# A change to a kernel

A Trainium2 kernel in raw Bass. Each change is traced through the code before it is run; then its result is given, and at the end why.

## The inputs

From the reference program:

~~~python
kernel_name = 'mk_prb_d1_jaxref_r4_f3f054'
_drawn_inputs = setup_inputs
def setup_inputs(seed: int=0):
    np.random.seed(seed)
    _w = jnp.asarray
    def _L0_attn_setup():
        import jax, jax.numpy as jnp
        import numpy as np
        LN_EPS = 1e-05
        def _phi(x):
            return jax.nn.elu(x) + 1.0
        key = jax.random.key(seed)
        ks = jax.random.split(key, 5)
        B, N, D = (4, 2048, 256)
        s = 1.0 / np.sqrt(D)
        return {'H': jax.random.normal(ks[0], (B, N, D), dtype=jnp.float32), 'W_qkv': jax.random.normal(ks[1], (3 * D, D), dtype=jnp.float32) * s, 'b_qkv': jax.random.normal(ks[2], (3 * D,), dtype=jnp.float32) * 0.01, 'W_proj': jax.random.normal(ks[3], (D, D), dtype=jnp.float32) * s, 'b_proj': jax.random.normal(ks[4], (D,), dtype=jnp.float32) * 0.01, 'gamma': jnp.ones((D,), dtype=jnp.float32), 'beta': jnp.zeros((D,), dtype=jnp.float32)}
    _L0_attn_in = _L0_attn_setup()
    def _L0_ffn_setup():
        import jax, jax.numpy as jnp
        import numpy as np
        D_IN, D_HID = (256, 1024)
        def _ternary(key, shape):
            return jax.random.randint(key, shape, -1, 2).astype(jnp.float32)
        def _tlin(x, w, s):
            return jnp.einsum('bsi,oi->bso', x, w) * s
        key = jax.random.key(seed)
        ks = jax.random.split(key, 12)
        inv = lambda fan: 1.0 / np.sqrt(fan).astype(np.float32)
        return {'x': jax.random.normal(ks[0], (4, 512, D_IN), dtype=jnp.float32), 'w1_w': _ternary(ks[1], (D_HID, D_IN)), 'w1_s': jax.random.uniform(ks[2], (D_HID,), dtype=jnp.float32) * inv(D_IN), 'w2_w': _ternary(ks[3], (D_HID, D_IN)), 'w2_s': jax.random.uniform(ks[4], (D_HID,), dtype=jnp.float32) * inv(D_IN), 'h1_w': _ternary(ks[5], (D_HID, D_HID)), 'h1_s': jax.random.uniform(ks[6], (D_HID,), dtype=jnp.float32) * inv(D_HID), 'h2_w': _ternary(ks[7], (D_HID, D_HID)), 'h2_s': jax.random.uniform(ks[8], (D_HID,), dtype=jnp.float32) * inv(D_HID), 'w3_w': _ternary(ks[9], (D_IN, D_HID)), 'w3_s': jax.random.uniform(ks[10], (D_IN,), dtype=jnp.float32) * inv(D_HID)}
    _L0_ffn_in = _L0_ffn_setup()
    _d = {'L0_attn_H': _L0_attn_in['H'], 'L0_attn_W_qkv': _L0_attn_in['W_qkv'], 'L0_attn_b_qkv': _L0_attn_in['b_qkv'], 'L0_attn_W_proj': _L0_attn_in['W_proj'], 'L0_attn_b_proj': _L0_attn_in['b_proj'], 'L0_attn_gamma': _L0_attn_in['gamma'], 'L0_attn_beta': _L0_attn_in['beta'], 'L0_ffn_w1_w': _L0_ffn_in['w1_w'], 'L0_ffn_w1_s': _L0_ffn_in['w1_s'], 'L0_ffn_w2_w': _L0_ffn_in['w2_w'], 'L0_ffn_w2_s': _L0_ffn_in['w2_s'], 'L0_ffn_h1_w': _L0_ffn_in['h1_w'], 'L0_ffn_h1_s': _L0_ffn_in['h1_s'], 'L0_ffn_h2_w': _L0_ffn_in['h2_w'], 'L0_ffn_h2_s': _L0_ffn_in['h2_s'], 'L0_ffn_w3_w': _L0_ffn_in['w3_w'], 'L0_ffn_w3_s': _L0_ffn_in['w3_s']}
    _x0 = _d['L0_attn_H']
    _d['L0_attn_H'] = jax.random.normal(jax.random.fold_in(jax.random.key(seed), 1), (16, 512, 256), dtype=_x0.dtype)
    del _x0
    return _d
def setup_inputs(seed=0):
    import zlib
    import numpy as np
    out = dict(_drawn_inputs(seed))
    spreads = {'L0_attn_gamma': (1.0, 0.2), 'L0_attn_beta': (0.0, 0.1)}
    factors = {}
    for name, (base, spread) in spreads.items():
        noise = np.random.default_rng([zlib.crc32(name.encode()), seed]).standard_normal(out[name].shape)
        drawn = base * np.exp(spread * noise) if base else spread * noise
        out[name] = jnp.asarray(drawn.astype(out[name].dtype))
    for name, factor in factors.items():
        out[name] = (out[name] * factor).astype(out[name].dtype)
    return out
~~~

## The kernel

This version passes the check below. Parts that the changes do not touch are left out, as marked.

~~~python
import concourse.bass as bass
from concourse import mybir
F32 = mybir.dt.float32
# ... lines 4 to 9 stand in the diff
P = 128
B, N, D = 16, 512, 256
HID = 1024
HEADS = 16
TC = N // P
# ... lines 15 to 20 stand in the diff
W_UP = W_GATE + DC * HID
W_OUT = W_UP + DC * HID
HK = HC // 2
HT = N // 2
BLOCK_COLS = HK * 2 * P
SETS = 4
A11, A12, A21, A22 = range(4)
PRODUCTS = 7
# ... lines 29 to 31 left out
RING_PARTS = ((0, 1), (1, 2), (3, 2), (5, 2))
# ... lines 33 to 39 left out
PLAIN_BANK = ({"C11": 4, "C12": 5, "C21": 0, "C22": 1}, {"C11": 2, "C12": 3, "C21": 4, "C22": 5},
              {"C11": 0, "C12": 1, "C21": 2, "C22": 3}, {"C11": 4, "C12": 5, "C21": 1, "C22": 2})
PLAIN_PLACE = ({A11: 0, A21: 1, A12: 2, A22: 3}, {A11: 4, A21: 5, A12: 6, A22: 0},
# ... lines 43 to 48 left out
PLAIN_HI = ("G0B11", "G0B12", "G0B2", "G1B11", "G1B12", "G1B2", "H0B11", "H0B12", "H0B21", "H0B22", "H1B11", "H1B12",
            "H1B21", "H1B22", "O0C11", "O0C12", "O0C21", "O0C22", "O1C11", "O1C12", "O1C21", "O1C22")
PLAIN_LO = ("G0B11", "G0B12", "G1B11", "G1B12", "G0B21", "G1B21", "G0B22", "G1B22", "H0B11", "H0B12", "H0B21",
# ... lines 52 to 66 left out
OUT_BANKS = (4, 0)
SLOTS = 7
A_SLOT = {"B11": 0, "T1": 1, "T3": 2, "B21": 3, "B22": 4, "T2": 5, "T4": 6}
H_SLOT = {"B11": 0, "T2": 1, "T3": 2, "B22": 3, "B21": 4, "T1": 5, "T4": 6}
# ... lines 71 to 74 left out
V_COLS = 4 * HC + DC
# ... lines 76 to 82 left out
CHECK_COLS = (BLOCKS_PER_TILE + GATE_PER_TILE + OUT_PER_TILE) // CHECKS
# ... lines 84 to 97 left out
KW = P + HH
HI = ("G0B11", "G0T1", "G0B2", "G0T2", "G0T4", "G1B11", "G0T3", "G1T1", "G1T2", "G1B2", "G1T3", "G1T4", "H0B11",
      "H0T2", "H0B22", "H0B21", "H0T1", "H1B11", "H1T1", "H0T3", "H1T2", "H1T3", "H1B21", "H1T4", "H0T4", "H1B22",
      "O0C11", "O0C12", "O0C22", "O0C21", "O1C22", "O1C12", "O1C11", "O1C21")
LO = ("G0B11", "G0T1", "G0T2", "G1B11", "G1T1", "G0T3", "G1T2", "G1T3", "G0B21", "G1B21", "G0T4", "G1T4", "G0B22",
# ... lines 103 to 107 left out
class Count:
    def __init__(self, sem, per, credit=0, unit=1):
        self.sem, self.per, self.credit, self.unit = sem, per, credit, unit
    def at(self, t, n):
        return t * (self.per * self.unit) + (self.credit + n + 1) * self.unit
class Named(Count):
    def __init__(self, sem, names, first=1):
        super().__init__(sem, len(names), -first * len(names))
# ... lines 116 to 118 left out
def block_kernel(nc, H, w_ffn, w_attn, vecs, rows, consts, out):
# ... lines 120 to 122 left out
    blocks_dram = nc.dram_tensor("weight_blocks", (P, SETS * (PRODUCTS + 1) * BLOCK_COLS), F32, kind="Internal").ap()
    top = [-(-nc.sbuf_base // 64) * 64]
    def sb(name, shape, dtype=F32, at=None):
# ... lines 126 to 131 stand in the diff
        return nc.alloc_sbuf_tensor_at(name, shape, dtype, offset=at)
# ... lines 133 to 141 stand in the diff
    vec = sb("vectors", [P, V_COLS])
    const = sb("constants", [P, 2 * P + HEADS // DC])
    ones = sb("ones", [P, 1])
    xnT_at = top[0]
    xnT = sb("xnT", [P, DC, 2, N], F32R)
    warm = sb("warm_up_zeros", [P, N], at=xnT_at)
    pair_bytes = 2 * SLOTS * 2 * HT * 4
    o_bytes = 2 * 4 * 2 * HT * 4
# ... lines 150 to 161 stand in the diff
    r_tmp = sb("relu_tmp", [P, DC * N], at=hb_at + zkv_bytes + tmp_bytes)
    q = sb("q", [P, DC, N], at=hb_at + zkv_bytes + 2 * tmp_bytes)
    kvb = sb("kv_by_head", [P, DC, KW], at=hb_at + zkv_bytes + 3 * tmp_bytes)
    assert zkv_bytes + 3 * tmp_bytes + kvb_bytes <= pair_bytes
    wqkv_raw = sb("wqkv_raw", [P, DC, 3 * D], at=ha_at)
# ... lines 167 to 172 stand in the diff
    scratch = sb("partial_sums", [P, 3, N])
    raw = sb("raw_weights", [P, CHECK_COLS], U32)
    low = sb("low_bits", [P, CHECK_COLS], U32)
    assert top[0] - z_at >= 4 * BLOCK_COLS * 4
    sums = sb("weight_sums", [P, 4, HK, 2 * P], at=z_at)
# ... lines 178 to 196 left out
    ps = nc.alloc_psum_tensor("ps", [P, 8, N], F32)
    ident, heads_mask, own_head = const[:, 0:P], const[:, P:2 * P], const[:, 2 * P:]
    o_norm, o_swap = e_tmp, r_tmp
    def gate_bank(o, j):
        return ps[:, 2 * (GATE_ORDER.index(o) % GATE_PAIRS) + j, :]
    def att_bank(step):
        return ps[:, 2 * GATE_PAIRS + step % 2, :]
# ... lines 204 to 209 left out
    def operands(group):
        buf, pair, slot = {"G0": (ha, 0, A_SLOT), "G1": (ha, 1, A_SLOT),
                           "H0": (hb, 0, H_SLOT), "H1": (ha, 0, H_SLOT)}[group]
        return buf[:, 2 * pair:2 * pair + 2], slot
    def values(group):
        buf, pair, slot = {"G0": (ha_values, 0, A_SLOT), "G1": (ha_values, 1, A_SLOT),
                           "H0": (hb_values, 0, H_SLOT), "H1": (ha_values, 0, H_SLOT)}[group]
        return buf[:, 2 * pair:2 * pair + 2], slot
    def hi_part(group, block):
        buf, slot = operands(group)
        return buf[:, :, slot[block], 0, :]
# ... lines 221 to 226 stand in the diff
    def sem(name):
        return nc.alloc_semaphore(name)
# ... lines 229 to 231 left out
    s_vec = sem("vectors_loaded")
# ... lines 233 to 242 left out
    exact_set = Count(sem("exact_weight_set_loaded"), 4, unit=16)
    exact_sum = Count(sem("exact_weight_sum_made"), 4)
# ... lines 245 to 250 stand in the diff
    s_first_one = sem("first_rstd_plus_one_made")
    s_xn_half = sem("first_xn_second_half_made")
    s_hi_w = sem("wqkv_hi_made")
    s_wq = sem("wq_parts_made")
    s_wkv = sem("wkv_parts_made")
# ... lines 256 to 278 left out
    plain_hi = Named(sem("plain_hi_made"), PLAIN_HI, 0)
    plain_lo = Named(sem("plain_lo_made"), PLAIN_LO, 0)
    prod = Named(sem("product_ready"), tuple(f"{s}P{i}" for s in range(4) for i in ORDER[s]))
    silu_made = Count(sem("silu_made"), HC)
    first_kept = Count(sem("first_product_kept"), 4, -4)
    gelu = Named(sem("gelu_made"), tuple(f"{s}{c}" for s in range(4) for c in GELUS[s]))
    hi = Named(sem("hi_made"), HI)
    xnT_hi = Count(sem("xnT_hi_made"), DC)
# ... lines 287 to 289 left out
    h_made = Count(sem("gated_value_made"), HC, HC)
    add = Named(sem("products_added"), tuple(f"{s}{c}" for s in range(4) for c in ADDS[s]))
    lo_half = Named(sem("lo_made"), LO)
# ... lines 293 to 298 stand in the diff
    last_read = Count(sem("last_output_first_chunk_read"), 1)
# ... lines 300 to 322 left out
    def bank_read(t, step):
        count, n = {A_T0: (xnT_split, 0), A_T1: (xnT_split, 1), A_Q0: (q_read, 0), A_Q1: (q_read, 1),
# ... lines 325 to 347 left out
    def plain_bank_read(s, c):
# ... lines 349 to 352 left out
        return plain_gelu.after(0, {(1, "C21"): "0C11", (1, "C22"): "0C12", (2, "C11"): "0C21", (2, "C12"): "0C22",
# ... lines 354 to 365 stand in the diff
    def lo_made(t, group, block):
        return lo_half.after(t, group + block)
    def difference_made(t, group, block):
        name = group + block
        return dve_t.after(t, name) if name in DVE_T else pool_t.after(t, name)
# ... lines 371 to 385 left out
    def over_tiles(eng, first, prologue, body, first_body=None):
# ... lines 387 to 406 left out
    def of_ring(buf, g):
        first, count = RING_PARTS[g]
        return buf[:, first:first + count]
    def part_weights(set_, g):
        first, count = RING_PARTS[g]
        at = (set_ * PRODUCTS + first) * BLOCK_COLS
        return blocks_dram[:, at:at + count * BLOCK_COLS].rearrange("p (i j o) -> p i j o", i=count, j=HK)
    def block_place(set_, i, count=1):
        at = (set_ * PRODUCTS + ring_place(i)) * BLOCK_COLS
        return blocks_dram[:, at:at + count * BLOCK_COLS]
    block = nc.Block()
    with block:
# ... lines 419 to 563 left out
                tt(value(group, "T1"), value(group, "B12"), value(group, "B11"), ALU.subtract).then_inc(pool_t.sem, 1)
# ... lines 565 to 567 left out
                tt(value(group, "T2"), value(group, "B22"), value(group, "T1"), ALU.subtract).then_inc(pool_t.sem, 1)
# ... lines 569 to 571 left out
                tt(value(group, "T3"), value(group, "B22"), value(group, "B12"), ALU.subtract).then_inc(pool_t.sem, 1)
# ... lines 573 to 575 left out
                tt(value(group, "T4"), value(group, "B21"), value(group, "T2"), ALU.subtract).then_inc(pool_t.sem, 1)
# ... lines 577 to 677 left out
        def _(pe):
# ... lines 679 to 760 left out
            def run(first, full):
                weights, out_weights, ring_weights = (w_full, w_out_full, ring_full) if full else (w, w_out, ring)
                as_used = (lambda ap: ap.bitcast(F32)) if full else (lambda ap: ap)
                def gate_group(t, o):
# ... lines 765 to 770 stand in the diff
                        pe.wait_ge(out_read.sem, out_read.at(t - 1, 1))
                    elif n >= GATE_PAIRS:
                        pe.wait_ge(h_made.sem, h_made.at(t, n - GATE_PAIRS))
                    for j, base in enumerate((W_GATE, W_UP)):
# ... lines 775 to 782 stand in the diff
                    group = (("G0", "G1") if s < 2 else ("H0", "H1"))[g]
                    firsts = (1, 6, 5) if s % 2 == 0 else (1, 6, 7)
                    lasts = (2, 4, 3)
                    bank = product_bank(s, i)
                    place = ring_place(i)
# ... lines 788 to 791 left out
                    buf, slot = operands(group)
                    for part in range(2):
                        if s % 2 == 0 and part == 0:
                            pe.wait_ge(*hi_made(t, group, block_of_b))
                        elif s % 2 == 0:
                            pe.wait_ge(*lo_made(t, group, block_of_b))
                        for m in range(2):
# ... lines 799 to 809 stand in the diff
                    half_product(t, s, i, 1).then_inc(prod.sem, 1)
                def plain_product(s, n):
                    a, b, c = PLAIN[n]
                    bank = ps[:, PLAIN_BANK[s][c], :]
# ... lines 814 to 816 left out
                    for g, group in enumerate(("G0", "G1") if s < 2 else ("H0", "H1")):
                        parts = plain_operand(group, b)
                        for part in range(2):
                            if s % 2 == 0 and part == 0:
                                pe.wait_ge(*plain_hi.after(0, group + ("B2" if group[0] == "G" and n >= 4 else b)))
                            elif s % 2 == 0:
# ... lines 823 to 830 stand in the diff
                    r.then_inc(plain_prod.sem, 1)
                def plain_out_group(half):
                    n = 1 - half
                    bank = ps[:, OUT_BANKS[half], :]
# ... lines 835 to 840 left out
                    for at, (p, c) in enumerate(((0, c1), (0, c2), (1, c1), (1, c2))):
                        for part in range(2):
                            pe.wait_ge(*(plain_hi, plain_lo)[part].after(0, f"O{p}{c}"))
                            for m in range(2):
                                k = 2 * p + m + (HK if c in ("C21", "C22") else 0)
                                wk = w_out[:, k * D:(k + 1) * D]
# ... lines 847 to 852 left out
                def out_group(t, half):
                    n = 1 - half
                    bank = ps[:, OUT_BANKS[half], :]
# ... lines 856 to 863 left out
                    for at, (p, c) in enumerate(order):
                        for part in range(2):
# ... lines 866 to 869 left out
                            for m in range(2):
                                k = 2 * p + m + (HK if c in ("C21", "C22") else 0)
                                wk = out_weights[:, k * D:(k + 1) * D]
# ... lines 873 to 1035 left out
        def _(act):
# ... lines 1037 to 1039 left out
            act.dma_start(wqkv_raw[:, :, D:], qkv_dram[:, :, D:]).then_inc(s_kv_raw, 16)
            act.dma_start(wproj_raw[:].rearrange("p k n -> p (k n)"), w_attn[:, DC * 3 * D:]).then_inc(s_proj_raw, 16)
            act.wait_ge(s_ones, 1)
            nc.scalar.activation(low_max[:], ones[:], ACT.Identity).then_inc(s_table, 1)
            def silu(t, o):
# ... lines 1045 to 1050 stand in the diff
                if isinstance(t, int) and t == 0:
                    act.wait_ge(s_first_shift, 1)
                else:
                    act.wait_ge(ln1_root.sem, ln1_root.at(t, 1))
                for c in range(chunks):
                    nc.scalar.activation(xn[:, c, :], x[:, c, :], ACT.Identity, scale=rstd[0][:, c:c + 1],
                                         bias=shift[0][:, c:c + 1]).then_inc(xn_made.sem, 1)
            def residual(t):
# ... lines 1059 to 1064 left out
                for c in range(TC):
                    nc.scalar.activation(acc[:, c, :], x[:, c, :], ACT.Identity, scale=rstd_and_one[:, c:c + 1],
                                         bias=shift[0][:, c:c + 1]).then_inc(x_sum.sem, 1)
            def ln2_normalise(t):
                act.wait_ge(ln2_root.sem, ln2_root.at(t, 1))
                for c in range(TC):
                    nc.scalar.activation(pn[:, c, :], pn[:, c, :], ACT.Identity, scale=rstd[1][:, c:c + 1],
# ... lines 1072 to 1087 stand in the diff
                                     ACT.Copy).then_inc(hi.sem, 1)
            def keep_first(t, s):
# ... lines 1090 to 1092 left out
                nc.scalar.activation(scratch[:, 0, :], product_bank(s, 1), ACT.Copy).then_inc(first_kept.sem, 1)
            def gelu_of(t, s, c, more=True):
# ... lines 1095 to 1100 left out
                for m in range(2):
                    o = 2 * (s % 2) + m + (HK if c in ("C21", "C22") else 0)
                    col = (V_HID1 if s < 2 else V_HID2) + o
                    if s < 2:
                        dst = value(f"H{s}", BLOCK_OF[c])[:, m, :]
                    else:
                        dst = hg_values[s - 2][:, m, O_SLOT[c], 1, :]
                    r = nc.scalar.activation(dst, src[:, m * HT:(m + 1) * HT], ACT.Gelu, scale=vec[:, col:col + 1])
# ... lines 1109 to 1115 stand in the diff
                tokens = att_bank(A_Q0 + c).rearrange("p (sg a b) -> p sg a b", sg=16, a=2)
                reorder = lambda tmp: tmp[:, c * N:(c + 1) * N].rearrange("p (sg b a) -> p sg a b", sg=16, a=2)
# ... lines 1118 to 1124 left out
            def rows_hi(t, a0):
                act.wait_ge(att_ready.sem, att_ready.at(t, A_R0 + a0))
                nc.scalar.activation(by_row(0, a0), from_transposed(a0), ACT.Copy).then_inc(ot_hi.sem, 1)
            def prologue(t):
# ... lines 1129 to 1131 left out
                act.wait_ge(s_vec, 16)
# ... lines 1133 to 1136 left out
            def plain_hi_of(group, block):
                hi_half, _, full = plain_operand(group, block)
                if group[0] == "G":
                    o = 2 * int(group[1]) + 1 + (HK if block == "B2" else 0)
# ... lines 1141 to 1153 stand in the diff
                                     ACT.Copy).then_inc(plain_hi.sem, 1)
            def plain_gelu_of(s, c):
# ... lines 1156 to 1158 left out
                for m in range(2):
                    o = 2 * (s % 2) + m + (HK if c in ("C21", "C22") else 0)
# ... lines 1161 to 1290 left out
        def _(dve):
# ... lines 1292 to 1311 left out
            def first_ln1_stats():
                for half in range(2):
# ... lines 1314 to 1323 left out
                    two = slice(2 * half, 2 * half + 2)
                    v.tensor_scalar(vare[0][:, two], mv[0][:, two, 1], EPS, None, ALU.add).then_inc(s_first_var, 1)
            def first_shift(half):
                two = slice(2 * half, 2 * half + 2)
                dve.wait_ge(s_first_rstd, half + 1)
                v.scalar_tensor_tensor(out=shift[0][:, two], in0=mv[0][:, two, 0], scalar=-1.0, in1=rstd[0][:, two],
# ... lines 1330 to 1337 stand in the diff
                v.scalar_tensor_tensor(out=q[:, c, :], in0=e_tmp[:, cols], scalar=1.0, in1=r_tmp[:, cols],
                                       op0=ALU.min, op1=ALU.add).then_inc(q_made.sem, 1)
            def z_step(t, c):
                dve.wait_ge(att_ready.sem, att_ready.at(t, A_C0 + c))
                blocks = lambda ap: ap.rearrange("p (k n) -> p k n", k=2 * DC)
                v.tensor_tensor(zkv[:, c, :, 0:P], blocks(att_bank(A_C0 + c)), blocks(rowv[:, R_BKV:R_BKV + 2 * D]),
# ... lines 1344 to 1350 left out
            def cut_kv(t, h):
                dve.wait_ge(s_const, 16)
                dve.wait_ge(att_ready.sem, att_ready.at(t, A_KV0 + h))
                bank = att_bank(A_KV0 + h)
                v.tensor_tensor(kvb[:, h, 0:P], bank[:, 0:P], heads_mask, ALU.mult).then_inc(kv_cut.sem, 1)
                v.tensor_scalar(kvb[:, h, P:], own_head, bank[:, P:P + 1], None, ALU.mult).then_inc(kv_cut.sem, 1)
            def normalise(t, pair):
                groups = (2 * pair, 2 * pair + 1)
                parts = lambda g: att_bank(A_S0 + g)[:, 0:DC * KW].rearrange("p (h n) -> p h n", h=DC)
# ... lines 1360 to 1366 left out
                dve.wait_ge(den_inverted.sem, den_inverted.at(t, pair))
                for g in groups:
                    inverse = den[:, g, :].rearrange("p (h n) -> p h n", h=DC).unsqueeze(3).to_broadcast([P, DC, HH, D // HEADS])
                    v.tensor_tensor(o_norm[:, g * D:(g + 1) * D].rearrange("p (v h n) -> p h n v", h=DC, n=HH),
                                    parts(g)[:, :, 0:P].rearrange("p h (n v) -> p h n v", n=HH), inverse,
                                    ALU.mult).then_inc(o_normed.sem, 1)
            def swap(t, pair):
                dve.wait_ge(o_normed.sem, o_normed.at(t, 2 * pair + 1))
                two = slice(2 * pair * D, (2 * pair + 2) * D)
                v.transpose(o_swap[:, two], o_norm[:, two]).then_inc(o_swapped.sem, 1)
            def rows_lo(t, a0):
                dve.wait_ge(ot_hi.sem, ot_hi.at(t, a0))
                v.tensor_tensor(by_row(1, a0), from_transposed(a0), by_row(0, a0).bitcast(F32),
                                ALU.subtract).then_inc(ot_split.sem, 1)
# ... lines 1381 to 1397 stand in the diff
                                hg[p][:, :, O_SLOT[c], 0, :].bitcast(F32), ALU.subtract).then_inc(lo_half.sem, 1)
# ... lines 1399 to 1405 stand in the diff
                                hg[p][:, :, O_SLOT[c], 0, :].bitcast(F32), ALU.subtract).then_inc(plain_lo.sem, 1)
            def t1_late(t):
                dve.wait_ge(*gelu.after(t, "1C12"))
                v.tensor_tensor(value("H1", "T1"), value("H1", "B12"), value("H1", "B11"),
                                ALU.subtract).then_inc(dve_t.sem, 1)
            def t2_late(t):
                dve.wait_ge(*prod.after(t, "1P4"))
                dve.wait_ge(*dve_t.after(t, "H1T1"))
                v.tensor_tensor(value("H1", "T2"), value("H1", "B22"), value("H1", "T1"),
                                ALU.subtract).then_inc(dve_t.sem, 1)
# ... lines 1416 to 1460 left out
            def output(t, n):
                dve.wait_ge(out_ready.sem, out_ready.at(t, n))
                half = 1 - n
                two = slice(2 * half, 2 * half + 2)
                parts = lambda ap: ap.rearrange("p (c d) -> p c d", c=2)
# ... lines 1466 to 1470 left out
            def last_output(t, turn):
                for i in range(2):
# ... lines 1473 to 1478 left out
                    part = scratch[:, 1, i * D:(i + 1) * D]
                    v.tensor_tensor(part, ps[:, (OUT_BANKS[0], 5)[i], 0:D], rowv[:, R_OUT:R_OUT + D],
                                    ALU.mult).then_inc(read.sem, 1)
# ... lines 1482 to 1486 left out
                    v.tensor_tensor(acc[:, i, :], acc[:, i, :], part, ALU.add).then_inc(made.sem, 1)
            def clear_low():
                for n in range(4):
                    dve.wait_ge(s_stored[SETS - 1][n], 16)
                v.memset(low[:], 0).then_inc(s_low0, 1)
                dve.wait_ge(s_low0, 1)
# ... lines 1493 to 1519 stand in the diff
                dve.wait_ge(s_wproj, 1)
                v.tensor_tensor(wproj[:, 1], wproj_raw[:], wproj[:, 0].bitcast(F32), ALU.subtract).then_inc(s_wproj, 1)
            def sum_of_weights(i, n):
                a = {b: ring[:, PLAIN_PLACE[i][b]].bitcast(F32) for b in PLAIN_BLOCKS}
# ... lines 1524 to 1532 left out
                elif n == 1:
                    dve.wait_ge(s_first[i][A11], 16)
                    v.tensor_tensor(s3, a[A11], a[A21], ALU.subtract).then_inc(s_sums[i], 1)
# ... lines 1536 to 1542 left out
            def exact_sums():
                a22, a21, a11, a12 = (sums[:, k] for k in range(4))
                for i in range(SETS):
                    dve.wait_ge(exact_set.sem, exact_set.at(i, 3))
                    v.tensor_tensor(a22, a21, a22, ALU.add).then_inc(exact_sum.sem, 1)
                    v.tensor_tensor(a21, a11, a21, ALU.subtract).then_inc(exact_sum.sem, 1)
                    dve.wait_ge(exact_sum.sem, exact_sum.at(i, 1))
                    v.tensor_tensor(a11, a22, a11, ALU.subtract).then_inc(exact_sum.sem, 1)
                    dve.wait_ge(exact_sum.sem, exact_sum.at(i, 2))
                    v.tensor_tensor(a12, a12, a11, ALU.subtract).then_inc(exact_sum.sem, 1)
            def run(first):
                checking = first == 0
                def prologue(t):
# ... lines 1556 to 1564 left out
                    transposed_lo(t, 0)
# ... lines 1566 to 1571 stand in the diff
                    if checking:
# ... lines 1573 to 1581 left out
                def first_body():
# ... lines 1583 to 1636 left out
                    plain_lo_of_output(0, "C21")
# ... lines 1638 to 1643 stand in the diff
                    plain_lo_of_output(1, "C12")
# ... lines 1645 to 1660 left out
                def body(t, more):
                    gated(t, 0)
                    gated(t, 4)
# ... lines 1664 to 1697 stand in the diff
                    add_c12(t, 0)
# ... lines 1699 to 1707 left out
                    ln2_stats(t)
# ... lines 1709 to 1741 stand in the diff
                    add_c12(t, 2)
# ... lines 1743 to 1752 left out
                        check_piece(t - 1, 1)
# ... lines 1754 to 1759 stand in the diff
                    lo_of_output(t, 0, "C12")
                    add_c12(t, 3)
                    if checking and not more:
                        check_piece(t, 3)
                        dve.wait_ge(piece_checked.sem, piece_checked.at(t, CHECKS - 1))
                        v.tensor_reduce(low_max[:], low[:], AX_X, ALU.max).then_inc(s_low_step, 1)
# ... lines 1766 to 1842 left out
~~~

## The check

Each version is built for the chip and then run in the instruction-level simulator with its race detector on. The run must end, and the outputs must be finite and agree with the reference within bounds. A version can fail by a data race, a semaphore race, a deadlock, NaN or inf, wrong values, a read of memory that it has not written, or a refusal by the build. The simulator fills memory that was never written with NaN and refuses most reads of bytes that still belong to an earlier tile. The race detector takes semaphore waits and drains, with what follows from them, as order. Queue order serves between TensorE's matmuls and transposes, except in the row-tile case below; on another engine it does not order a compute instruction's write after an earlier compute instruction's read, whatever the distance. It also counts as data races, when nothing orders them, two engines on one PSUM bank and 32-partition quadrant, reads included; two matmuls from different row tiles of one tiling mode into one bank and quadrant; and two Pool instructions in which different Q7 cores both read or both write the same 16 partitions, the cores being counted from each operand's start partition. A wait on an engine's compute instruction covers its earlier compute instructions. Most reads of SBUF or PSUM bytes last written under another tensor's name are refused, padding included.

## Change 1, to the kernel above

~~~diff
--- before.py
+++ after.py
@@ -4,6 +4,8 @@
 F32R = mybir.dt.float32r
 U32 = mybir.dt.uint32
 I32 = mybir.dt.int32
+F16 = mybir.dt.float16
+BF16 = mybir.dt.bfloat16
 ALU = mybir.AluOpType
 ACT = mybir.ActivationFunctionType
 AX_X = mybir.AxisListType.X
@@ -15,6 +17,7 @@
 DC = D // P
 HC = HID // P
 EPS = 1e-5
+LIFT = 4096.0
 F_HID = 2 * DC * HID
 F_OUT = F_HID + 2 * HC * HID
 W_GATE = 0
@@ -126,6 +129,8 @@
         size = 4
         for n in shape[1:]:
             size *= n
+        if dtype in (F16, BF16):
+            size //= 2
         if at is None:
             at = top[0]
             top[0] += -(-size // 32) * 32
@@ -133,9 +138,11 @@
     w_at = top[0]
     w = sb("w_ffn", [P, W_OUT], F32R)
     w_full = sb("w_ffn_full", [P, W_OUT], at=w_at)
+    w_short = sb("w_ffn_high_halves", [P, 2 * W_OUT], BF16, at=w_at)
     ring_at = top[0]
     ring = sb("hidden_weights", [P, PRODUCTS, HK, 2 * P], F32R)
     ring_full = sb("hidden_weights_full", [P, PRODUCTS, HK, 2 * P], at=ring_at)
+    ring_short = sb("hidden_weights_high_halves", [P, PRODUCTS, HK, 4 * P], BF16, at=ring_at)
     wqkv = sb("wqkv_parts", [P, 2, DC, 3 * D], F32R)
     wproj = sb("wproj_parts", [P, 2, 2, D], F32R)
     rowv = sb("row_vectors", [P, R_COLS])
@@ -150,12 +157,14 @@
     ha_at = top[0]
     ha = sb("operands_a", [P, HK, SLOTS, 2, HT], F32R)
     ha_values = sb("values_a", [P, HK, SLOTS, 2, HT], at=ha_at)
+    ha_short = sb("lo_a_in_16_bits", [P, HK, SLOTS, 2, 2 * HT], F16, at=ha_at)
     top[0] = max(top[0], ha_at + pair_bytes + 2 * o_bytes)
     hg = [sb(f"hidden_out_{p}", [P, 2, 4, 2, HT], F32R, at=ha_at + pair_bytes + p * o_bytes) for p in range(2)]
     hg_values = [sb(f"values_out_{p}", [P, 2, 4, 2, HT], at=ha_at + pair_bytes + p * o_bytes) for p in range(2)]
     hb_at = top[0]
     hb = sb("operands_b", [P, 2, SLOTS, 2, HT], F32R)
     hb_values = sb("values_b", [P, 2, SLOTS, 2, HT], at=hb_at)
+    hb_short = sb("lo_b_in_16_bits", [P, 2, SLOTS, 2, 2 * HT], F16, at=hb_at)
     zkv_bytes, tmp_bytes, kvb_bytes = 4 * TC * 2 * DC * VW, 4 * DC * N, 4 * DC * KW
     zkv = sb("zkv", [P, TC, 2 * DC, VW], at=hb_at)
     e_tmp = sb("exp_tmp", [P, DC * N], at=hb_at + zkv_bytes)
@@ -167,6 +176,7 @@
     ot_at = top[0]
     ot = sb("attention_by_row", [P, 2, 2, N], F32R)
     xn = sb("xn", [P, TC, D], at=ot_at)
+    xnT_short = sb("xnT_lo_in_16_bits", [P, DC, N], F16, at=ot_at + TC * D * 4)
     z_at = top[0]
     w_out = sb("w_out", [P, HC * D], F32R)
     w_out_full = sb("w_out_full", [P, HC * D], at=z_at)
@@ -221,6 +231,12 @@
     def lo_part(group, block):
         buf, slot = operands(group)
         return buf[:, :, slot[block], 1, :]
+    def short_lo_part(group, block):
+        buf, pair, slot = {"G0": (ha_short, 0, A_SLOT), "G1": (ha_short, 1, A_SLOT),
+                           "H0": (hb_short, 0, H_SLOT), "H1": (ha_short, 0, H_SLOT)}[group]
+        return buf[:, 2 * pair:2 * pair + 2, slot[block], 1, 0:HT]
+    def high_halves(first, count):
+        return slice(2 * first + 1, 2 * (first + count), 2)
     def value(group, block):
         buf, slot = values(group)
         return buf[:, :, slot[VALUE_AT[block]], 1, :]
@@ -245,6 +261,7 @@
     exact_stored = Count(sem("exact_weight_sum_stored"), 4, unit=16)
     s_reload = sem("full_weights_loaded")
     s_table = sem("activation_table_loaded")
+    s_lowered = sem("scales_lowered")
     s_first_var = sem("first_var_made")
     s_first_rstd = sem("first_rstd_made")
     s_first_shift = sem("first_shift_made")
@@ -293,6 +310,7 @@
     dve_t = Named(sem("difference_made_by_dve"), DVE_T)
     pool_t = Named(sem("difference_made_by_pool"), POOL_T)
     xnT_split = Count(sem("xnT_split"), DC)
+    xnT_cut = Count(sem("xnT_lo_cut_to_16_bits"), 1)
     out_read = Count(sem("output_group_read"), 2, 2)
     out_made = Count(sem("output_half_made"), 2)
     last_ready = Count(sem("last_output_first_chunk_ready"), 1)
@@ -354,12 +372,12 @@
                                     (2, "C21"): "1C11", (2, "C22"): "1C12", (3, "C11"): "1C21", (3, "C12"): "1C22",
                                     (3, "C21"): "2C12", (3, "C22"): "2C21"}[s, c])
     def plain_operand(group, block):
-        buf, full, pair = {"G0": (ha, ha_values, 0), "G1": (ha, ha_values, 1),
-                           "H0": (hb, hb_values, 0), "H1": (ha, ha_values, 0)}[group]
+        buf, full, short, pair = {"G0": (ha, ha_values, ha_short, 0), "G1": (ha, ha_values, ha_short, 1),
+                                  "H0": (hb, hb_values, hb_short, 0), "H1": (ha, ha_values, ha_short, 0)}[group]
         slot = (PLAIN_G if group[0] == "G" else PLAIN_H)[block]
         two = slice(2 * pair, 2 * pair + 2)
         value_slot = A_SLOT["T1"] if group[0] == "G" and block == "B11" else slot
-        return buf[:, two, slot, 0, :], buf[:, two, slot, 1, :], full[:, two, value_slot, 1, :]
+        return buf[:, two, slot, 0, :], short[:, two, slot, 1, 0:HT], full[:, two, value_slot, 1, :]
     def hi_made(t, group, block):
         name = "B2" if group[0] == "G" and block in ("B21", "B22") else block
         return hi.after(t, group + name)
@@ -765,6 +783,7 @@
                     n = GATE_ORDER.index(o)
                     if n == 0 and not full:
                         pe.wait_ge(s_w_gate, 16)
+                        pe.wait_ge(xnT_cut.sem, xnT_cut.at(t, 0))
                     if n == 0:
                         pe.wait_ge(out_read.sem, out_read.at(t - 1, 0))
                     elif n == 2:
@@ -775,8 +794,12 @@
                         for k in range(DC):
                             wk = weights[:, base + k * HID + o * P:base + k * HID + (o + 1) * P]
                             for part in range(2):
-                                r = mm(gate_bank(o, j), wk, as_used(xnT[:, k, part, :]),
-                                       start=k == 0 and part == 0, stop=k == DC - 1 and part == 1)
+                                if part == 1 and not full:
+                                    r = mm(gate_bank(o, j), w_short[:, high_halves(base + k * HID + o * P, P)],
+                                           xnT_short[:, k, :], start=False, stop=k == DC - 1)
+                                else:
+                                    r = mm(gate_bank(o, j), wk, as_used(xnT[:, k, part, :]),
+                                           start=k == 0 and part == 0, stop=k == DC - 1 and part == 1)
                     r.then_inc(gate_ready.sem, 1)
                 def half_product(t, s, i, g):
                     block_of_b = X_OF[i]
@@ -799,11 +822,17 @@
                             for j in range(2):
                                 begins = m == 0 and g == 0 and part == 0 and j == 0
                                 ends = m == 1 and g == 1 and part == 1 and j == 1
-                                r = mm(bank[:, m * HT:(m + 1) * HT],
-                                       ring_weights[:, place, 2 * g + j, m * P:(m + 1) * P],
-                                       as_used(buf[:, j, slot[block_of_b], part, :]),
-                                       start=i in firsts and begins, stop=i in lasts and ends,
-                                       skip_group_check=True)
+                                if part == 1 and not full:
+                                    r = mm(bank[:, m * HT:(m + 1) * HT],
+                                           ring_short[:, place, 2 * g + j, high_halves(m * P, P)],
+                                           short_lo_part(group, block_of_b)[:, j, :],
+                                           start=False, stop=i in lasts and ends, skip_group_check=True)
+                                else:
+                                    r = mm(bank[:, m * HT:(m + 1) * HT],
+                                           ring_weights[:, place, 2 * g + j, m * P:(m + 1) * P],
+                                           as_used(buf[:, j, slot[block_of_b], part, :]),
+                                           start=i in firsts and begins, stop=i in lasts and ends,
+                                           skip_group_check=True)
                     return r
                 def product(t, s, i):
                     half_product(t, s, i, 0)
@@ -823,8 +852,11 @@
                                 pe.wait_ge(*plain_lo.after(0, group + b))
                             for m in range(2):
                                 for j in range(2):
-                                    r = mm(bank[:, m * HT:(m + 1) * HT],
-                                           ring[:, PLAIN_PLACE[s][a], 2 * g + j, m * P:(m + 1) * P], parts[part][:, j, :],
+                                    if part == 0:
+                                        wk = ring[:, PLAIN_PLACE[s][a], 2 * g + j, m * P:(m + 1) * P]
+                                    else:
+                                        wk = ring_short[:, PLAIN_PLACE[s][a], 2 * g + j, high_halves(m * P, P)]
+                                    r = mm(bank[:, m * HT:(m + 1) * HT], wk, parts[part][:, j, :],
                                            start=n < 4 and g == 0 and part == 0 and m == 0 and j == 0,
                                            stop=n >= 4 and g == 1 and part == 1 and m == 1 and j == 1,
                                            skip_group_check=True)
@@ -1045,6 +1077,8 @@
                 n = GATE_ORDER.index(o)
                 act.wait_ge(gate_ready.sem, gate_ready.at(t, n))
                 act.wait_ge(h_made.sem, h_made.at(t, n - 2))
+                if isinstance(t, int) and t == 0 and n == 0:
+                    act.wait_ge(s_lowered, 1)
                 nc.scalar.activation(gate[:, n % 2, :], gate_bank(o, 0), ACT.Silu,
                                      scale=vec[:, V_GATE + o:V_GATE + o + 1]).then_inc(silu_made.sem, 1)
             def ln1_apply(t, chunks=TC):
@@ -1072,16 +1106,18 @@
                                          bias=shift[1][:, c:c + 1]).then_inc(ln2_norm.sem, 1)
             def hi_of_block(t, group, block):
                 act.wait_ge(*value_made(t, group, block))
-                nc.scalar.activation(hi_part(group, block), value(group, block), ACT.Copy).then_inc(hi.sem, 1)
+                nc.scalar.activation(hi_part(group, block), value(group, block), ACT.Copy,
+                                     scale=LIFT).then_inc(hi.sem, 1)
             def hi_of_lower(t, group):
                 act.wait_ge(*value_made(t, group, "B22"))
                 buf, slot = operands(group)
                 two = slice(slot["B21"], slot["B22"] + 1)
                 nc.scalar.activation(buf[:, :, two, 0, :], values(group)[0][:, :, two, 1, :],
-                                     ACT.Copy).then_inc(hi.sem, 1)
+                                     ACT.Copy, scale=LIFT).then_inc(hi.sem, 1)
             def hi_of_difference(t, group, block):
                 act.wait_ge(*difference_made(t, group, block))
-                nc.scalar.activation(hi_part(group, block), value(group, block), ACT.Copy).then_inc(hi.sem, 1)
+                nc.scalar.activation(hi_part(group, block), value(group, block), ACT.Copy,
+                                     scale=LIFT).then_inc(hi.sem, 1)
             def hi_of_output(t, p, c):
                 act.wait_ge(*gelu.after(t, f"{2 + p}{c}"))
                 nc.scalar.activation(hg[p][:, :, O_SLOT[c], 0, :], hg_values[p][:, :, O_SLOT[c], 1, :],
@@ -1109,7 +1145,7 @@
                 r.then_inc(gelu.sem, 1)
             def transposed_hi(t, c):
                 act.wait_ge(att_ready.sem, att_ready.at(t, A_T0 + c))
-                nc.scalar.activation(xnT[:, c, 0, :], att_bank(A_T0 + c), ACT.Copy).then_inc(xnT_hi.sem, 1)
+                nc.scalar.activation(xnT[:, c, 0, :], att_bank(A_T0 + c), ACT.Copy, scale=LIFT).then_inc(xnT_hi.sem, 1)
             def q_act(t, c):
                 act.wait_ge(att_ready.sem, att_ready.at(t, A_Q0 + c))
                 bias = vec[:, V_BQ + c:V_BQ + c + 1]
@@ -1141,13 +1177,13 @@
                     act.wait_ge(h_made.sem, h_made.at(0, GATE_ORDER.index(o)))
                 else:
                     act.wait_ge(*plain_gelu.after(0, f"{group[1]}C{block[1:]}"))
-                nc.scalar.activation(hi_half, full, ACT.Copy).then_inc(plain_hi.sem, 1)
+                nc.scalar.activation(hi_half, full, ACT.Copy, scale=LIFT).then_inc(plain_hi.sem, 1)
             def plain_hi_of_lower(group):
                 pair = int(group[1])
                 act.wait_ge(h_made.sem, h_made.at(0, GATE_ORDER.index(2 * pair + 1 + HK)))
                 two = slice(PLAIN_G["B21"], PLAIN_G["B22"] + 1)
                 nc.scalar.activation(ha[:, 2 * pair:2 * pair + 2, two, 0, :], ha_values[:, 2 * pair:2 * pair + 2, two, 1, :],
-                                     ACT.Copy).then_inc(plain_hi.sem, 1)
+                                     ACT.Copy, scale=LIFT).then_inc(plain_hi.sem, 1)
             def plain_hi_of_output(p, c):
                 act.wait_ge(*plain_gelu.after(0, f"{2 + p}{c}"))
                 nc.scalar.activation(hg[p][:, :, O_SLOT[c], 0, :], hg_values[p][:, :, O_SLOT[c], 1, :],
@@ -1330,8 +1366,12 @@
                                        op0=ALU.mult, op1=ALU.mult).then_inc(s_first_shift, 1)
             def transposed_lo(t, c):
                 dve.wait_ge(xnT_hi.sem, xnT_hi.at(t, c))
-                v.tensor_tensor(xnT[:, c, 1, :], att_bank(A_T0 + c), xnT[:, c, 0, :].bitcast(F32),
-                                ALU.subtract).then_inc(xnT_split.sem, 1)
+                v.scalar_tensor_tensor(out=xnT[:, c, 1, :], in0=att_bank(A_T0 + c), scalar=LIFT,
+                                       in1=xnT[:, c, 0, :].bitcast(F32), op0=ALU.mult,
+                                       op1=ALU.subtract).then_inc(xnT_split.sem, 1)
+            def cut_lo(t):
+                dve.wait_ge(xnT_split.sem, xnT_split.at(t, DC - 1))
+                v.tensor_copy(xnT_short[:], xnT[:, :, 1, :].bitcast(F32)).then_inc(xnT_cut.sem, 1)
             def phi_q(t, c):
                 dve.wait_ge(q_read.sem, q_read.at(t, c))
                 cols = slice(c * N, (c + 1) * N)
@@ -1381,17 +1421,21 @@
             def gated(t, o):
                 n = GATE_ORDER.index(o)
                 dve.wait_ge(silu_made.sem, silu_made.at(t, n))
+                if isinstance(t, int) and t == 0 and n == 0:
+                    dve.wait_ge(s_lowered, 1)
                 first = A_SLOT[VALUE_AT["B11"]] if o < HK else A_SLOT[VALUE_AT["B21"]]
                 two = lambda ap: ap.rearrange("p (h n) -> p h n", h=2)
                 v.scalar_tensor_tensor(out=ha_values[:, o % HK, first:first + 2, 1, :], in0=two(gate_bank(o, 1)),
                                        scalar=vec[:, V_UP + o:V_UP + o + 1], in1=two(gate[:, n % 2, :]),
                                        op0=ALU.mult, op1=ALU.mult).then_inc(h_made.sem, 1)
-            def lo(t, group, block):
+            def lo(t, group, block, full):
                 dve.wait_ge(*hi_made(t, group, block))
                 if block in ("T1", "T2", "B21", "B22"):
                     dve.wait_ge(*lo_place_free(t, group, block))
-                v.tensor_tensor(lo_part(group, block), value(group, block), hi_part(group, block).bitcast(F32),
-                                ALU.subtract).then_inc(lo_half.sem, 1)
+                part = lo_part(group, block) if full else short_lo_part(group, block)
+                v.scalar_tensor_tensor(out=part, in0=value(group, block), scalar=LIFT,
+                                       in1=hi_part(group, block).bitcast(F32), op0=ALU.mult,
+                                       op1=ALU.subtract).then_inc(lo_half.sem, 1)
             def lo_of_output(t, p, c):
                 dve.wait_ge(*hi.after(t, f"O{p}{c}"))
                 v.tensor_tensor(hg[p][:, :, O_SLOT[c], 1, :], hg_values[p][:, :, O_SLOT[c], 1, :],
@@ -1399,7 +1443,8 @@
             def plain_lo_of(group, block):
                 hi_half, lo_half_, full = plain_operand(group, block)
                 dve.wait_ge(*plain_hi.after(0, group + ("B2" if group[0] == "G" and block[1] == "2" else block)))
-                v.tensor_tensor(lo_half_, full, hi_half.bitcast(F32), ALU.subtract).then_inc(plain_lo.sem, 1)
+                v.scalar_tensor_tensor(out=lo_half_, in0=full, scalar=LIFT, in1=hi_half.bitcast(F32), op0=ALU.mult,
+                                       op1=ALU.subtract).then_inc(plain_lo.sem, 1)
             def plain_lo_of_output(p, c):
                 dve.wait_ge(*plain_hi.after(0, f"O{p}{c}"))
                 v.tensor_tensor(hg[p][:, :, O_SLOT[c], 1, :], hg_values[p][:, :, O_SLOT[c], 1, :],
@@ -1493,27 +1538,32 @@
             def check_piece(turn, j):
                 dve.wait_ge(piece_checked.sem, piece_checked.at(turn, j - 1))
                 dve.wait_ge(piece_loaded[j].sem, piece_loaded[j].at(turn, 0))
-                v.scalar_tensor_tensor(out=low[:], in0=raw[:], scalar=0xFFF, in1=low[:],
+                v.scalar_tensor_tensor(out=low[:], in0=raw[:], scalar=0xFFFF, in1=low[:],
                                        op0=ALU.bitwise_and, op1=ALU.bitwise_or).then_inc(piece_checked.sem, 1)
             def second_half_of_xn():
                 dve.wait_ge(s_first_rstd, 2)
                 for c in (2, 3):
                     v.tensor_scalar(xn[:, c, :], x[:, c, :], mv[0][:, c, 0:1], rstd[0][:, c:c + 1],
                                     ALU.subtract, ALU.mult).then_inc(s_xn_half, 1)
+            def lower_scales():
+                dve.wait_ge(s_vec, 16)
+                v.tensor_scalar(vec[:, 0:4 * HC], vec[:, 0:4 * HC], 1.0 / LIFT, None, ALU.mult).then_inc(s_lowered, 1)
             def split_q_weights():
                 of_q = slice(0, D)
                 dve.wait_ge(s_q_raw, 16)
-                v.tensor_copy(wqkv[:, 0, :, of_q], wqkv_raw[:, :, of_q]).then_inc(s_hi_w, 1)
+                v.tensor_scalar(wqkv[:, 0, :, of_q], wqkv_raw[:, :, of_q], 1.0 / LIFT, None, ALU.mult).then_inc(s_hi_w, 1)
                 dve.wait_ge(s_hi_w, 1)
-                v.tensor_tensor(wqkv[:, 1, :, of_q], wqkv_raw[:, :, of_q], wqkv[:, 0, :, of_q].bitcast(F32),
-                                ALU.subtract).then_inc(s_wq, 1)
+                v.scalar_tensor_tensor(out=wqkv[:, 1, :, of_q], in0=wqkv_raw[:, :, of_q], scalar=1.0 / LIFT,
+                                       in1=wqkv[:, 0, :, of_q].bitcast(F32), op0=ALU.mult,
+                                       op1=ALU.subtract).then_inc(s_wq, 1)
             def split_kv_weights():
                 of_kv = slice(D, 3 * D)
                 dve.wait_ge(s_kv_raw, 16)
-                v.tensor_copy(wqkv[:, 0, :, of_kv], wqkv_raw[:, :, of_kv]).then_inc(s_hi_w, 1)
+                v.tensor_scalar(wqkv[:, 0, :, of_kv], wqkv_raw[:, :, of_kv], 1.0 / LIFT, None, ALU.mult).then_inc(s_hi_w, 1)
                 dve.wait_ge(s_hi_w, 2)
-                v.tensor_tensor(wqkv[:, 1, :, of_kv], wqkv_raw[:, :, of_kv], wqkv[:, 0, :, of_kv].bitcast(F32),
-                                ALU.subtract).then_inc(s_wkv, 1)
+                v.scalar_tensor_tensor(out=wqkv[:, 1, :, of_kv], in0=wqkv_raw[:, :, of_kv], scalar=1.0 / LIFT,
+                                       in1=wqkv[:, 0, :, of_kv].bitcast(F32), op0=ALU.mult,
+                                       op1=ALU.subtract).then_inc(s_wkv, 1)
             def split_proj_weights():
                 dve.wait_ge(s_proj_raw, 16)
                 v.tensor_copy(wproj[:, 0], wproj_raw[:]).then_inc(s_wproj, 1)
@@ -1566,6 +1616,8 @@
                     transposed_lo(t, 1)
                     if checking:
                         split_kv_weights()
+                        lower_scales()
+                    cut_lo(t)
                     phi_q(t, 0)
                     phi_q(t, 1)
                     put_ones(t)
@@ -1638,6 +1690,7 @@
                     plain_lo_of_output(0, "C22")
                     transposed_lo(1, 0)
                     transposed_lo(1, 1)
+                    cut_lo(1)
                     ln2_gain_and_shift(0)
                     ln2_sum(0)
                     plain_lo_of_output(1, "C11")
@@ -1664,34 +1717,34 @@
                     cut_kv(t, 0)
                     gated(t, 1)
                     cut_kv(t, 1)
-                    lo(t, "G0", "B11")
-                    lo(t, "G0", "T1")
+                    lo(t, "G0", "B11", first > 0)
+                    lo(t, "G0", "T1", first > 0)
                     gated(t, 5)
                     normalise(t, 0)
                     gated(t, 2)
-                    lo(t, "G0", "T2")
+                    lo(t, "G0", "T2", first > 0)
                     gated(t, 6)
                     swap(t, 0)
                     gated(t, 3)
-                    lo(t, "G1", "B11")
+                    lo(t, "G1", "B11", first > 0)
                     gated(t, 7)
                     normalise(t, 1)
-                    lo(t, "G1", "T1")
-                    lo(t, "G0", "T3")
-                    lo(t, "G1", "T2")
+                    lo(t, "G1", "T1", first > 0)
+                    lo(t, "G0", "T3", first > 0)
+                    lo(t, "G1", "T2", first > 0)
                     swap(t, 1)
                     add_u(t, 0)
-                    lo(t, "G1", "T3")
-                    lo(t, "G0", "B21")
-                    lo(t, "G1", "B21")
+                    lo(t, "G1", "T3", first > 0)
+                    lo(t, "G0", "B21", first > 0)
+                    lo(t, "G1", "B21", first > 0)
                     if checking and not more:
                         check_piece(t - 1, 0)
                     add_w(t, 0)
-                    lo(t, "G0", "T4")
-                    lo(t, "G1", "T4")
+                    lo(t, "G0", "T4", first > 0)
+                    lo(t, "G1", "T4", first > 0)
                     add_c22(t, 0)
-                    lo(t, "G0", "B22")
-                    lo(t, "G1", "B22")
+                    lo(t, "G0", "B22", first > 0)
+                    lo(t, "G1", "B22", first > 0)
                     rows_lo(t, 0)
                     if checking and not more:
                         check_piece(t - 1, 1)
@@ -1709,33 +1762,33 @@
                     if checking and not more:
                         check_piece(t - 1, 3)
                     add_v(t, 1)
-                    lo(t, "H0", "B11")
-                    lo(t, "H0", "T1")
-                    lo(t, "H0", "T2")
+                    lo(t, "H0", "B11", first > 0)
+                    lo(t, "H0", "T1", first > 0)
+                    lo(t, "H0", "T2", first > 0)
                     add_c22(t, 1)
                     add_c12(t, 1)
-                    lo(t, "H1", "B11")
-                    lo(t, "H0", "B21")
+                    lo(t, "H1", "B11", first > 0)
+                    lo(t, "H0", "B21", first > 0)
                     t1_late(t)
                     t2_late(t)
-                    lo(t, "H1", "T1")
+                    lo(t, "H1", "T1", first > 0)
                     add_c21(t, 1)
-                    lo(t, "H1", "T2")
+                    lo(t, "H1", "T2", first > 0)
                     if checking and not more:
                         check_piece(t, 0)
                     if more:
-                        lo(t, "H1", "B21")
+                        lo(t, "H1", "B21", first > 0)
                     add_u(t, 2)
                     if not more:
-                        lo(t, "H1", "B21")
-                    lo(t, "H0", "T3")
-                    lo(t, "H1", "T3")
-                    lo(t, "H0", "T4")
+                        lo(t, "H1", "B21", first > 0)
+                    lo(t, "H0", "T3", first > 0)
+                    lo(t, "H1", "T3", first > 0)
+                    lo(t, "H0", "T4", first > 0)
                     add_w(t, 2, more)
                     add_c22(t, 2)
-                    lo(t, "H1", "T4")
-                    lo(t, "H0", "B22")
-                    lo(t, "H1", "B22")
+                    lo(t, "H1", "T4", first > 0)
+                    lo(t, "H0", "B22", first > 0)
+                    lo(t, "H1", "B22", first > 0)
                     if checking and not more:
                         check_piece(t, 1)
                     add_c21(t, 2)
@@ -1754,6 +1807,8 @@
                     if more:
                         transposed_lo(t + 1, 1)
                     add_v(t, 3)
+                    if more:
+                        cut_lo(t + 1)
                     lo_of_output(t, 0, "C22")
                     add_c22(t, 3)
                     lo_of_output(t, 0, "C21")
~~~

### Trace

1. The hunks, in order.
   - Constants: `F16`, `BF16` and `LIFT = 4096.0`. `sb` halves the byte size for 16-bit dtypes.
   - New names over old addresses: `w_short` (at `w_at`), `ring_short` (at `ring_at`), `ha_short`, `hb_short`, and `xnT_short` (at `ot_at + TC * D * 4`).
   - Helpers `short_lo_part` and `high_halves`. Semaphores `s_lowered` and `xnT_cut`.
   - `plain_operand` returns a 16-bit lo part.
   - PE: gate, Strassen and plain products with part 1 take 16-bit operands when not `full`. The gate group also waits on `xnT_cut`.
   - ACT: hi copies take `scale=LIFT`. The first silu waits on `s_lowered`.
   - DVE: lo parts are `value*LIFT - hi`. `cut_lo`, `lower_scales`, the wqkv splits divided by `LIFT`, and a mask of `0xFFFF` are new. `lo` gains an argument `full`.

2. Do the sizes and places hold? `w_short` has 2*W_OUT elements of 2 bytes, which equals W_OUT words of 4 bytes. `ring_short` has 4*P halves per row against 2*P words, also equal. `ha_short` and `hb_short` have 2*HT halves against HT words. `xnT_short` is 2*512*2 = 2048 bytes at offset 4096 of `ot`, which is 2*2*512*4 = 8192 bytes, so it lies inside `ot[:, 1, 0, :]`. `xn` takes 4*256*4 = 4096 bytes and ends where `xnT_short` begins. None of these names adds space.

3. Are the index patterns right? `slice(2 * first + 1, 2 * (first + count), 2)` with first=0 and count=128 gives 1, 3, ..., 255, which is 128 elements. With m=1 it gives 257 to 511, inside 512. These are the upper halves of the little-endian words. The start is 2 bytes past a word, which the Trainium skill's SBUF page allows for a 2-byte dtype, as the rule is a multiple of the element size. PE reads bf16 stationary and fp16 moving data from SBUF and writes fp32 PSUM; neither operand is fp32.

4. Is the scaling closed? In the FFN, hi and lo carry 4096 and the PSUM sum carries 4096. `vec[:, 0:4 * HC]` is divided by `LIFT`, and `gated`, silu and gelu use it as a scale. `V_COLS = 4 * HC + DC` leaves the DC columns alone, consistent with the bias read at `V_BQ + c`; the line that places V_BQ is left out. In attention, xnT carries 4096 and both wqkv parts carry 1/4096. The output operands `hg` keep plain `ACT.Copy` and are unlifted. A later run with `first > 0` still lifts and does not lower again, because of `if checking:`. Powers of two change no mantissa, and the lifted residuals sit near the size of the values, within fp16. This closes.

5. Are bf16 weights exact? They are ternary, and the Strassen sums are small integers, so the low 16 bits are zero. The mask `0xFFFF` now tests exactly what bf16 drops. Values hold.

6. Can `s_lowered` hang or race? DVE increments it once in its prologue after `s_vec` reaches 16. ACT and DVE wait for 1 at tile 0's first gate. Later gelu reads of `vec` sit behind that ACT wait. The only earlier ACT reads shown are of the `V_BQ` columns, which are not written. No cycle appears.

7. Can `xnT_cut` miscount? `Count(..., 1)` gives `at(0,0)` = 1, `at(1,0)` = 2 and `at(t,0)` = t+1. The prologue cuts tile 0, `first_body` has `cut_lo(1)`, and each body cuts t+1 if `more`. This matches the one cut per tile. `cut_lo` first waits for both `xnT_split` increments, which also orders the DVE read after the DVE write.

8. Does `xnT_short` race with `ot`? `cut_lo(t + 1)` stands after `ln2_stats(t)` and `add_v(t, 3)`, which follow the projection of tile t. `rows_lo(t, 0)` overwrites these bytes after `gated(t, 7)`, whose wait goes through silu to `gate_ready` of the last gate group, so the PE reads are complete. The rows_lo place in `first_body` is left out. No fault shows in the printed lines.

9. Is the in-place narrowing safe? `lo` writes fp16 at byte 2k of each row while its value may be read at byte 4k. The write stays at or behind the read in ascending order, and scalar_tensor_tensor takes a second tensor input, so a single tensor cannot be split over both read ports. PE then reads `short_lo_part`, under the same name that `lo` wrote. Part 1 therefore has a matching writer for `ha_short`, `hb_short` and `xnT_short`.

10. Who writes `w_short` and `ring_short`? In the gate group, PE reads `w_short[:, high_halves(base + k * HID + o * P, P)]` after `pe.wait_ge(s_w_gate, 16)`. That wait belongs to the load of unchanged code, which cannot name `w_short`, since the name is introduced by this diff. No hunk adds a DMA, copy or memset into `w_short`. The same goes for `ring_short`: it is read in `half_product` and in the plain products, and its bytes come through the unchanged ring loads.

11. Could the read still count as the same tensor? `w_short = sb("w_ffn_high_halves", ..., at=w_at)` is a separate allocation by `nc.alloc_sbuf_tensor_at`, not a bitcast of `w`. The check refuses most reads of bytes last written under another tensor's name. The surrounding code keeps to this: `hi_of_lower` reads through `values(group)` what was written as a value, and `sum_of_weights` uses `ring[...].bitcast(F32)`, which keeps the name. The new weight reads do not. The exact load line is left out, but every possible writer predates the new name, so no line can close this.

12. Is it met on every schedule? Tile 0's first gate group has `full` false and reaches k=0, part=1, as its second matmul. It reads the odd halves of the gate weights through `w_short`. This comes before any Strassen or plain product and does not depend on timing.

13. Weighing: scaling, counts, the overlap in `ot` and the dtypes all hold on the printed lines. The one open place is the pair of new weight names, read by PE and written by nobody under those names. The first such read is certain and early, so the forecast is a refused read at the first gate product. The remaining doubt is whether the simulator treats the two allocations at one address as distinct here.

Verdict before the run: it reads memory that it has not written, or goes out of bounds (chance of passing: 36 in 100).

### Result

The version read memory that it had not written, or went out of bounds.

~~~text
RuntimeError: Attempt to read data for sbuf tensor w_ffn_high_halves_51 (id: 8) accessed memory that's potentially conflicting with
  - w_ffn_49 (line 137, 
~~~

## Why change 1 failed

Another version passed the same check. Against the failing version:

~~~diff
--- before.py
+++ after.py
@@ -138,11 +138,9 @@
     w_at = top[0]
     w = sb("w_ffn", [P, W_OUT], F32R)
     w_full = sb("w_ffn_full", [P, W_OUT], at=w_at)
-    w_short = sb("w_ffn_high_halves", [P, 2 * W_OUT], BF16, at=w_at)
     ring_at = top[0]
     ring = sb("hidden_weights", [P, PRODUCTS, HK, 2 * P], F32R)
     ring_full = sb("hidden_weights_full", [P, PRODUCTS, HK, 2 * P], at=ring_at)
-    ring_short = sb("hidden_weights_high_halves", [P, PRODUCTS, HK, 4 * P], BF16, at=ring_at)
     wqkv = sb("wqkv_parts", [P, 2, DC, 3 * D], F32R)
     wproj = sb("wproj_parts", [P, 2, 2, D], F32R)
     rowv = sb("row_vectors", [P, R_COLS])
@@ -235,8 +233,8 @@
         buf, pair, slot = {"G0": (ha_short, 0, A_SLOT), "G1": (ha_short, 1, A_SLOT),
                            "H0": (hb_short, 0, H_SLOT), "H1": (ha_short, 0, H_SLOT)}[group]
         return buf[:, 2 * pair:2 * pair + 2, slot[block], 1, 0:HT]
-    def high_halves(first, count):
-        return slice(2 * first + 1, 2 * (first + count), 2)
+    def high_halves(weights):
+        return weights.bitcast(BF16)[:, 1::2]
     def value(group, block):
         buf, slot = values(group)
         return buf[:, :, slot[VALUE_AT[block]], 1, :]
@@ -795,7 +793,7 @@
                             wk = weights[:, base + k * HID + o * P:base + k * HID + (o + 1) * P]
                             for part in range(2):
                                 if part == 1 and not full:
-                                    r = mm(gate_bank(o, j), w_short[:, high_halves(base + k * HID + o * P, P)],
+                                    r = mm(gate_bank(o, j), high_halves(wk),
                                            xnT_short[:, k, :], start=False, stop=k == DC - 1)
                                 else:
                                     r = mm(gate_bank(o, j), wk, as_used(xnT[:, k, part, :]),
@@ -824,7 +822,7 @@
                                 ends = m == 1 and g == 1 and part == 1 and j == 1
                                 if part == 1 and not full:
                                     r = mm(bank[:, m * HT:(m + 1) * HT],
-                                           ring_short[:, place, 2 * g + j, high_halves(m * P, P)],
+                                           high_halves(ring[:, place, 2 * g + j, m * P:(m + 1) * P]),
                                            short_lo_part(group, block_of_b)[:, j, :],
                                            start=False, stop=i in lasts and ends, skip_group_check=True)
                                 else:
@@ -855,7 +853,7 @@
                                     if part == 0:
                                         wk = ring[:, PLAIN_PLACE[s][a], 2 * g + j, m * P:(m + 1) * P]
                                     else:
-                                        wk = ring_short[:, PLAIN_PLACE[s][a], 2 * g + j, high_halves(m * P, P)]
+                                        wk = high_halves(ring[:, PLAIN_PLACE[s][a], 2 * g + j, m * P:(m + 1) * P])
                                     r = mm(bank[:, m * HT:(m + 1) * HT], wk, parts[part][:, j, :],
                                            start=n < 4 and g == 0 and part == 0 and m == 0 and j == 0,
                                            stop=n >= 4 and g == 1 and part == 1 and m == 1 and j == 1,
~~~

The message names `w_ffn_high_halves_51` as the tensor read and lists `w_ffn_49` as in conflict; the message is cut off there. The change adds `w_short = sb("w_ffn_high_halves", [P, 2 * W_OUT], BF16, at=w_at)`, a separate allocation over the bytes of `w`. No hunk writes through it. The gate weights reach those bytes under another name, `w` by the message; the load itself is left out. In the first gate group with `full` false, part 1 at k=0 passes `w_short[:, high_halves(base + k * HID + o * P, P)]` to the matmul. The check's text decides it: most reads of bytes last written under another tensor's name are refused, this matmul's among them.

The repair drops `w_short` and takes `weights.bitcast(BF16)[:, 1::2]` of `wk`, so the same odd halves are read under the name `w`. `ring_short` had the same fault, likely met later, and is replaced alike.

For the checker this is a cure: owner and reader are now one tensor. The addresses and halves read do not change: `2 * first + 1` up to `2 * (first + count)` is the same set. `pe.wait_ge(s_w_gate, 16)` stands before the read in both versions, and the skill's SBUF page allows a bf16 operand 2 bytes past a 4-byte boundary. So the printed lines show no fault here beyond the checker's refusal; no run on a chip is shown.

The trace in hindsight. The forecast was right. Steps 10 to 12 decided it: `w_short` is read by PE, no hunk writes it, and the first gate group meets it at its second matmul. The load lines were left out, so step 10 argued from the name being new, and the message bears that out.

In step 7, "each body cuts t+1 if `more`. This matches the one cut per tile" rests on the left-out callers; its counts 1, 2 and t+1 recount correctly. Step 8 likewise rests on the unseen `rows_lo` place.

The result settles the doubt in step 13: two allocations at one address are distinct to the simulator. The passing version keeps the scaling, `cut_lo` and `xnT_short`.

To carry over. When a change reads existing SBUF bytes at another dtype through a new allocation at the same address, check who writes under that new name; a bitcast of the written tensor keeps the name this simulator goes by.
